# A change to a kernel

A Trainium2 kernel in raw Bass. Each change is traced through the code before it is run; then its result is given, and at the end why.

## The inputs

The reference program's inputs, by name, type and shape:

~~~text
x: float32 [8, 512, 2048]
ctx_4096: float32 [8, 512, 2048]
mask_Bx1x4096_ff1: float32 [8, 1, 2048]
g_xattn: float32 [1]
g_ffn: float32 [1]
L0_xattn_Wq: float32 [256, 512]
L0_xattn_bq: float32 [256]
L0_xattn_Wk: float32 [256, 512]
L0_xattn_bk: float32 [256]
L0_xattn_Wv: float32 [256, 512]
L0_xattn_bv: float32 [256]
L0_xattn_Wo: float32 [512, 256]
L0_xattn_bo: float32 [512]
L0_ffn_router_weight: float32 [64, 2048]
L0_ffn_router_bias: float32 [64]
L0_ffn_expert_bias: float32 [64, 2048]
~~~

## The kernel

This version passes the check below. Parts that the changes do not touch are left out, as marked.

~~~python
from contextlib import ExitStack
import concourse.bass as bass
from concourse import mybir
F32 = mybir.dt.float32
F32R = mybir.dt.float32r
BF16 = mybir.dt.bfloat16
F16 = mybir.dt.float16
ALU = mybir.AluOpType
ACT = mybir.ActivationFunctionType
AX = mybir.AxisListType
NB, D, S = 8, 512, 2048
DT = D // 128
E = 256
H, DH = 8, 32
W = 128
U = 256
NU = S // U
SB = S // 128
NX = 64
EPS = 1e-5
SHIFT = 9.0
BIG = 1e9
QSCALE = 1.0 / float(DH) ** 0.5
def bf16_parts(v):
    import numpy as np
    parts, rest = [], np.float32(v)
    for _ in range(3):
        bits = np.array([rest], np.float32).view(np.uint32)
        bits = (bits + 0x7FFF + ((bits >> 16) & 1)) & np.uint32(0xFFFF0000)
        p = bits.view(np.float32)[0]
        parts.append(float(p))
        rest = np.float32(rest - p)
    return parts
SLOTS = dict(z32=-22, z_hi=-19, z_lo=-18, q=-16, q_hi=-14, q_lo=-13, k=-13, k32=-11, k_hi=-10, k_lo=-9, mk=-22, rows=-20, v=-8, v32=-7, v1=-6, vr=-5, v2=-4, v3=-3, S=0, top=1, exp=2, PT=3, pt_hi=4, pt_lo=5, PV=6, on=7, gelu=39, g2=40, OT=42, ot_hi=43, ot_lo=44, WO=45, x1=46, WO_gap=2, bn2=49, norm2=26, R0=29, R_gap=17, h=0, hT=2, ht_hi=3, ht_lo=4, R=5, L=5, LT=6, c_top=7, c_exp=8, c_w=9, wT=11, wt_hi=12, wt_lo=13, xa=10, mix=14, x2=15, bn1=70, norm1=103)
SIDE = dict(z_lo="gpsimd", k_lo="gpsimd", vr="gpsimd", v3="gpsimd")
class Queues:
    def __init__(self, make):
        self.make, self.sems, self.count = make, {}, {}
        self.list = {e: [] for e in ("sync", "scalar", "vector", "gpsimd", "tensor")}
        self.seen = {e: {} for e in self.list}
    def op(self, eng, sem, fn, *waits, inc=1):
        if sem not in self.sems:
            self.sems[sem], self.count[sem] = self.make(sem), 0
        for name, n in waits:
            if self.seen[eng].get(name, 0) < n:
                self.seen[eng][name] = n
                self.list[eng].append(("wait", name, n))
        self.count[sem] += inc
        self.list[eng].append(("do", fn, sem, inc))
        return sem, self.count[sem]
    def wait(self, eng, *waits):
        for name, n in waits:
            if self.seen[eng].get(name, 0) < n:
                self.seen[eng][name] = n
                self.list[eng].append(("wait", name, n))
    def play(self, eng, e):
        for it in self.list[eng]:
            if it[0] == "wait":
                e.wait_ge(self.sems[it[1]], it[2])
            else:
                it[1](e).then_inc(self.sems[it[2]], it[3])
def gated_block_kernel(nc, x, ctx, mask, g_x, g_f, wqT, wkT, wvT, woT, bq, bk, bv, bo, wrT, rb, eb, out):
    with ExitStack() as st:
        def sb(name, shape, dt=F32):
            return st.enter_context(nc.sbuf_tensor(name, shape, dt))
        def pb(name):
            return st.enter_context(nc.psum_tensor(name, [128, 512], F32))
        Q = Queues(lambda n: st.enter_context(nc.semaphore("s_" + n)))
        op = Q.op
        X = [sb(f"X{i}", [128, DT, S]) for i in range(2)]
        wqk_hi = sb("wqk_hi", [128, DT, 2 * E], F32R)
        wqk_lo = sb("wqk_lo", [128, DT, 2 * E], F32R)
        wv = sb("wv", [128, DT, E])
        wo_hi = sb("wo_hi", [128, 2, D], F32R)
        wo_lo = sb("wo_lo", [128, 2, D], F32R)
        wr2 = sb("wr2", [128, SB, 2 * NX], F32R)
        eb2 = sb("eb2", [128, S], F32R)
        kz_hi = [sb(f"kz_hi{i}", [128, 2, 4, U], F32R) for i in range(2)]
        kz_lo = [sb(f"kz_lo{i}", [128, 2, 4, U], F32R) for i in range(2)]
        z32 = sb("z32", [128, DT, U])
        z_hi = sb("z_hi", [128, DT, U], F32R)
        z_lo = sb("z_lo", [128, DT, U], F32R)
        cx = [sb(f"cx{i}", [128, DT, W]) for i in range(3)]
        q_hi = [sb(f"q_hi{i}", [128, 2, U], F32R) for i in range(2)]
        q_lo = [sb(f"q_lo{i}", [128, 2, U], F32R) for i in range(2)]
        k32 = sb("k32", [128, 2, U])
        k_hi = sb("k_hi", [128, 2, U], F32R)
        k_lo = sb("k_lo", [128, 2, U], F32R)
        NP = 2
        P32 = [sb(f"P32_{i}", [128, 4, W]) for i in range(NP)]
        pt_hi = [sb(f"pt_hi{i}", [128, 4, W], F16) for i in range(2)]
        pt_lo = [sb(f"pt_lo{i}", [128, 4, W], F16) for i in range(2)]
        NV = 3
        NRW = 5
        LATER = -6
        v32 = sb("v32", [128, H, DH])
# ... lines 97 to 99 left out
        ot_hi = sb("ot_hi", [128, 2, U], F32R)
        ot_lo = sb("ot_lo", [128, 2, U], F32R)
        hc = [sb(f"hc{i}", [128, 2, U]) for i in range(2)]
        ht_hi = sb("ht_hi", [128, 2, U], F32R)
        ht_lo = sb("ht_lo", [128, 2, U], F32R)
        rows = [sb(f"rows{i}", [128, U], BF16) for i in range(NRW)]
        mk = [sb(f"mk{i}", [128, U]) for i in range(2)]
# ... lines 107 to 110 left out
        cst = sb("cst", [128, 24])
        bvb = sb("bvb", [128, E])
        rbb = sb("rbb", [128, NX])
# ... lines 114 to 116 left out
        bn2 = sb("bn2", [128, DT, 4, 6])
        mv2 = sb("mv2", [128, DT, 2])
# ... lines 119 to 122 left out
        L = sb("L", [128, U])
        lg = sb("lg", [128, 2, NX])
        lr = sb("lr", [128, 2, NX])
        ex = sb("ex", [128, 2, NX])
        w2 = sb("w2", [128, 2, 2 * NX])
        t8 = sb("t8", [128, 2, 8])
        sc = sb("sc", [128, 2, 8])
        wt_hi = sb("wt_hi", [128, 2, 128], F32R)
        wt_lo = sb("wt_lo", [128, 2, 128], F32R)
        half = sb("half", [128, DT])
        NR = 6
        ring = [pb(f"ring{i}") for i in range(NR)]
        idle = [(i, ()) for i in range(NR)]
        PO = pb("PO")
        PR = pb("PR")
        def take():
            assert idle, "no bank: its readers are queued too late"
            i, w = idle.pop(0)
            return i, ring[i], w
        def give(i, *readers):
            idle.append((i, readers))
        def mm(*parts):
            def fn(e):
                for o, a, b, s0, s1 in parts:
                    last = e.matmul(o, a, b, start=s0, stop=s1)
                return last
            return fn
        def tr(*parts):
            def fn(e):
                for o, a, i in parts:
                    last = e.transpose(o, a, i)
                return last
            return fn
        def f32(ap):
            return ap.bitcast(F32)
        BQ, BK, TG, TF, SH, M05 = 0, 2, 4, 5, 6, 7
        stage = X[1]
        wst = stage[:, 0, :].rearrange("p (k n) -> p k n", k=DT)
        def load(sem, dst, src, *waits):
            return op("sync", sem, lambda e: e.dma_start(dst, src), *waits, inc=16)
        xv = x.rearrange("b (t p) s -> b t p s", p=128)
        ov = out.rearrange("b (t p) s -> b t p s", p=128)
        cv = ctx.rearrange("b (t p) s -> b p t s", p=128)
        mflat = mask.rearrange("b o s -> (b o) s")
        load("w_x", cst[:, TG:TG + 1], g_x[None, :].to_broadcast([128, 1]))
        load("w_x", cst[:, TF:TF + 1], g_f[None, :].to_broadcast([128, 1]))
        load("w_x", cst[:, BQ:BQ + 2], bq)
        t_small = load("w_x", cst[:, BK:BK + 2], bk)
        x_in = [[load(f"x0_{t}", X[0][:, t, :], xv[0, t]) for t in range(DT)]]
        load("w_qk", wst[:, :, 0:E], wqT.rearrange("(k p) n -> p k n", p=128))
        t_qk = load("w_qk", wst[:, :, E:2 * E], wkT.rearrange("(k p) n -> p k n", p=128))
        t_wv = load("w_v", wv[:], wvT.rearrange("(k p) n -> p k n", p=128))
        t_bv = load("w_v", bvb[:], bv[None, :].to_broadcast([128, E]))
        mT = stage[:, 1, 0:128]
        t_mT = load("w_mT", mT, mflat.rearrange("b (w i) -> (b w) i", i=128))
        mneg = stage[:, 1, 640:768]
        wost = stage[:, 1, 1024:2048].rearrange("p (k n) -> p k n", k=2)
        t_wo = load("w_o", wost, woT.rearrange("(k p) n -> p k n", p=128))
        bost = stage[0:6, 2, 0:512]
        t_bo = load("w_bo", bost, bo[None, :].to_broadcast([6, D]))
        t_rb = load("w_rb", rbb[:], rb[None, :].to_broadcast([128, NX]))
        wrst = stage[:, 3, 0:1024].rearrange("p (k n) -> p k n", k=SB)
        t_wr = load("w_r", wrst, wrT.rearrange("(k p) n -> p k n", p=128))
        def G(sem, fn, *w):
            return op("gpsimd", sem, fn, *w)
        def V(sem, fn, *w):
            return op("vector", sem, fn, *w)
        def A(sem, fn, *w):
            return op("scalar", sem, fn, *w)
        def Z(sem, fn, *w):
            return op(SIDE[sem], sem, fn, *w)
        def T(sem, fn, *w):
            return op("tensor", sem, fn, *w)
        a = G("g_set", lambda e: e.memset(ident[:], 0.0))
        t_id = G("g_set", lambda e: e.affine_select(out=ident[:], in_=ident[:], compare_op=ALU.not_equal, fill=1.0,
                                                   base=0, pattern=[[-1, 128]], channel_multiplier=1), a)
        b = G("g_set", lambda e: e.memset(id2[:], 0.0))
        b = G("g_set", lambda e: e.affine_select(out=id2[:], in_=id2[:], compare_op=ALU.not_equal, fill=1.0,
                                                 base=0, pattern=[[-1, NX]], channel_multiplier=1), b)
        t_id2 = G("g_set", lambda e: e.affine_select(out=id2[:], in_=id2[:], compare_op=ALU.not_equal, fill=1.0,
                                                     base=-NX, pattern=[[-1, NX]], channel_multiplier=1), b)
        G("g_set", lambda e: e.memset(half[:], -0.5))
        t_cst = G("g_set", lambda e: e.memset(cst[:, SH:SH + 1], SHIFT))
        t_vone = [G("g_set", lambda e, i=i, k=k: e.memset(vp[i][k][:, :, DH:DH + 1], 1.0 if k == 0 else 0.0))
                  for i in range(NV) for k in range(3)][-1]
        a = V("v_set", lambda e: e.memset(ones3[:], 1.0))
        bz = V("v_set", lambda e: e.memset(bo6[:], 0.0))
        for i in range(NRW):
            t_rz = V("v_set", lambda e, i=i: e.memset(rows[i][:], 0.0))
        a = G("g_set", lambda e: e.affine_select(out=ones3[:], in_=ones3[:], compare_op=ALU.is_ge, fill=0.0,
                                                 base=-6, pattern=[[0, 128]], channel_multiplier=1), a)
        t_ones3 = G("g_set", lambda e: e.affine_select(out=ones3[:], in_=ones3[:], compare_op=ALU.is_ge, fill=0.0,
                                                       base=8, pattern=[[0, 128]], channel_multiplier=-1), a)
        for i in range(2):
            G("g_kz", lambda e, i=i: e.memset(f32(kz_hi[i][:]), 0.0))
            t_kz0 = G("g_kz", lambda e, i=i: e.memset(f32(kz_lo[i][:]), 0.0))
        t_tg = A("a_set", lambda e: e.activation(cst[:, TG:TG + 2], cst[:, TG:TG + 2], ACT.Tanh), t_small)
        t_bq = V("v_set", lambda e: e.tensor_scalar(cst[:, BQ:BQ + 2], cst[:, BQ:BQ + 2], QSCALE, None, ALU.mult), t_small)
        def stats1(b, t, r, xin):
            return V("bn1", lambda e: e.bn_stats(bnst[:, t, r, :], X[b % 2][:, t, r * 512:(r + 1) * 512]), xin)
        def norm1(b, last, free):
            l = ln1[b % 2]
            for t in range(DT):
                v = V("bn1a", lambda e, t=t: e.bn_aggr(mv[:, t, :], bnst[:, t, :, :].rearrange("p a c -> p (a c)")), last, free)
            V("bn1b", lambda e: e.tensor_scalar(l[:, 0, :], mv[:, :, 0], -1.0, None, ALU.mult), v)
            v = V("bn1b", lambda e: e.tensor_scalar(l[:, 1, :], mv[:, :, 1], EPS, None, ALU.add))
            return G("rstd1", lambda e: e.tensor_tensor(l[:, 2, :], l[:, 1, :], half[:], ALU.pow), v)
        for t in range(DT):
            for r in range(4):
                last = stats1(0, t, r, x_in[0][t])
        n1 = {0: norm1(0, last, t_cst)}
        V("v_w", lambda e: e.tensor_scalar(wst[:, :, 0:E], wst[:, :, 0:E], QSCALE, None, ALU.mult), t_qk)
        a = V("v_w", lambda e: e.tensor_copy(wqk_hi[:, :, E:2 * E], wst[:, :, E:2 * E]))
        a = V("v_w", lambda e: e.tensor_copy(wqk_hi[:, :, 0:E], wst[:, :, 0:E]), a)
        t_wqk = V("v_w", lambda e: e.tensor_tensor(wqk_lo[:], wst, f32(wqk_hi[:]), ALU.subtract), a)
        tgr = stage[:, 1, 128:256]
        keep = stage[:, 1, 256:640].bitcast(BF16).rearrange("p (k i) -> p k i", k=6)
        rows_d = nc.dram_tensor("rows_d", (9, 128, 128), BF16, kind="Internal").ap()
        V("v_m", lambda e: e.tensor_scalar(tgr, mT, cst[:, TG:TG + 1], None, ALU.mult), t_mT, t_tg)
        a = V("v_m", lambda e: e.tensor_scalar(mneg, mT, 0.0, 1.0, ALU.is_gt, ALU.subtract))
        for k, part in enumerate(bf16_parts(BIG)):
            V("v_m", lambda e, k=k, part=part: e.tensor_scalar(keep[:, 3 + k, :], mneg, part, None, ALU.mult), a)
        a = V("v_m", lambda e: e.tensor_copy(keep[:, 0, :], tgr), a)
        a = V("v_m", lambda e: e.tensor_tensor(tgr, tgr, keep[:, 0, :], ALU.subtract), a)
        a = V("v_m", lambda e: e.tensor_copy(keep[:, 1, :], tgr), a)
        a = V("v_m", lambda e: e.tensor_tensor(keep[:, 2, :], tgr, keep[:, 1, :], ALU.subtract), a)
        for k0, src in ((0, keep[:, 0:2, :]), (2, keep[:, 0:3, :]), (5, keep[:, 0:1, :]), (6, keep[:, 3:6, :])):
            n = src.shape[1]
            t_keep = load("rows_d", rows_d[k0:k0 + n].rearrange("k p i -> p k i"), src, a)
        i, bank, w = take()
        a = T("setT", lambda e, bank=bank: e.transpose(bank[:, 0:128], mT, ident[:]), t_mT, t_id, *w)
        t_tgm = V("v_m", lambda e, bank=bank: e.tensor_scalar(tgm[:], bank[:, 0:128], cst[:, TG:TG + 1], None, ALU.mult), a, t_tg)
        give(i, t_tgm)
        def load_rows(u):
            free = (st_["WO", u - NRW, 1],) if u >= NRW else (t_keep, t_rz)
            st_["rows", u] = load(f"rows{u % NRW}", rows[u % NRW][0:9, :],
                                  rows_d[:, 2 * u:2 * u + 2, :].rearrange("k w i -> k (w i)"), *free)
        xin = {0: x_in[0]}
        st_ = {}
        def load_ctx(p):
            b, w = divmod(p, S // W)
            i = p % 3
            free = (st_["v", p - 3],) if p >= 3 else ()
            st_["cx", p] = load(f"cx{i}", cx[i][:], cv[b][:, :, w * W:(w + 1) * W], *free)
        def load_mask(u):
            b, c = divmod(u, NU)
            i = u % 2
            free = (st_["k32", u - 2],) if u >= 2 else ()
            t = load(f"mk{i}", mk[i][:], mflat[b:b + 1, c * U:(c + 1) * U].to_broadcast([128, U]), *free)
            st_["mk", u] = G("mk01", lambda e: e.tensor_scalar(mk[i][:], mk[i][:], 0.0, None, ALU.is_gt), t)
        def z_full(u):
            b, c = divmod(u, NU)
            l = ln1[b % 2]
            free = (st_["z_lo", u - 1],) if u else ()
            for t in range(DT):
                z = G("z32", lambda e, t=t: e.tensor_scalar(z32[:, t, :], X[b % 2][:, t, c * U:(c + 1) * U],
                                                            l[:, 0, t:t + 1], l[:, 2, t:t + 1], ALU.add, ALU.mult),
                      n1[b], *free)
            st_["z32", u] = z
        def z_high(u):
            free = (st_["qk", u - 1, 1, 1],) if u else ()
            st_["z_hi", u] = A("z_hi", lambda e: e.activation(z_hi[:], z32[:], ACT.Copy), st_["z32", u], *free)
        def z_low(u):
            free = (st_["qk", u - 1, 1, 1],) if u else ()
            st_["z_lo", u] = Z("z_lo", lambda e: e.tensor_tensor(z_lo[:], z32[:], f32(z_hi[:]), ALU.subtract),
                               st_["z_hi", u], *free)
        def project(u, kind, m):
            if m == 0:
                st_["qkb", u, kind] = take()
            i, bank, w = st_["qkb", u, kind]
            parts = []
            n = 0
            for t in range(DT):
                cols = slice(kind * E + m * 128, kind * E + (m + 1) * 128)
                for a_, z_ in ((wqk_hi, z_hi), (wqk_lo, z_hi), (wqk_hi, z_lo)):
                    parts.append((bank[:, m * U:(m + 1) * U], a_[:, t, cols], z_[:, t, :], n == 0, n == 3 * DT - 1))
                    n += 1
            st_["qk", u, kind, m] = T("qk", mm(*parts), st_["z_hi", u], st_["z_lo", u], t_wqk, *w)
        def q_high(u):
            i, bank, _ = st_["qkb", u, 0]
            free = (st_["S", 4 * (u - 2) + 3],) if u >= 2 else ()
            for m in range(2):
                st_["q_hi", u] = A("q_hi", lambda e, m=m: e.activation(
                    q_hi[u % 2][:, m, :], bank[:, m * U:(m + 1) * U], ACT.Identity, bias=cst[:, BQ + m:BQ + m + 1]),
                    st_["qk", u, 0, 1], t_bq, *free)
        def q_low(u):
            i, bank, _ = st_["qkb", u, 0]
            free = (st_["S", 4 * (u - 2) + 3],) if u >= 2 else ()
            for m in range(2):
                l = V("q_lo", lambda e, m=m: e.scalar_tensor_tensor(
                    out=q_lo[u % 2][:, m, :], in0=bank[:, m * U:(m + 1) * U], scalar=cst[:, BQ + m:BQ + m + 1],
                    in1=f32(q_hi[u % 2][:, m, :]), op0=ALU.add, op1=ALU.subtract), st_["q_hi", u], t_bq, *free)
            give(i, l)
            st_["q", u] = (st_["q_hi", u], l)
        def k_full(u):
            i, bank, _ = st_["qkb", u, 1]
            free = (st_["k_lo", u - 1],) if u else ()
            for m in range(2):
                v = V("k32", lambda e, m=m: e.scalar_tensor_tensor(
                    out=k32[:, m, :], in0=bank[:, m * U:(m + 1) * U], scalar=cst[:, BK + m:BK + m + 1], in1=mk[u % 2][:],
                    op0=ALU.add, op1=ALU.mult), st_["qk", u, 1, 1], st_["mk", u], *free)
            give(i, v)
            st_["k32", u] = v
        def k_spread(u, n, src, dst, tok):
            free = (st_["S", 4 * (u - 2) + 3],) if u >= 2 else (t_kz0,)
            for g in range(4):
                q = load(f"kz{u % 2}_{n}", f32(dst[32 * g:32 * g + 32, :, g, :]), f32(src[32 * g:32 * g + 32, :, :]),
                         tok, *free)
            st_["kz", u, n] = q
        def k_high(u):
            free = (st_["kz", u - 1, 0],) if u else ()
            h = A("k_hi", lambda e: e.activation(k_hi[:], k32[:], ACT.Copy), st_["k32", u], *free)
            st_["k_hi", u] = h
            k_spread(u, 0, k_hi, kz_hi[u % 2], h)
        def k_low(u):
            free = (st_["kz", u - 1, 1],) if u else ()
            l = Z("k_lo", lambda e: e.tensor_tensor(k_lo[:], k32[:], f32(k_hi[:]), ALU.subtract), st_["k_hi", u],
                  st_["k32", u], *free)
            st_["k_lo", u] = l
            k_spread(u, 1, k_lo, kz_lo[u % 2], l)
        def v_mm(p):
            i, bank, w = take()
            c = cx[p % 3]
            st_["v", p] = T("v", mm(*[(bank[:, 0:E], c[:, k, :], wv[:, k, :], k == 0, k == DT - 1) for k in range(DT)]),
                            st_["cx", p], t_wv, *w)
            st_["vb", p] = i, bank
            if p + 3 < 2 * TU:
                load_ctx(p + 3)
        def v_full(p):
            i, bank = st_["vb", p]
            prev = (st_["v3", p - 1],) if p else ()
            a = V("v32", lambda e: e.tensor_tensor(v32[:], bank[:, 0:E].rearrange("p (h d) -> p h d", h=H),
                                                   bvb[:].rearrange("p (h d) -> p h d", h=H), ALU.add),
                  st_["v", p], t_bv, *prev)
            give(i, a)
            st_["v32", p] = a
        def v_1(p):
            free = (st_["PV", 2 * (p - NV) + 1],) if p >= NV else (t_vone,)
            st_["v1", p] = A("v1", lambda e: e.activation(vp[p % NV][0][:, :, 0:DH], v32[:], ACT.Copy), st_["v32", p], *free)
        def v_r(p):
            st_["vr", p] = Z("vr", lambda e: e.tensor_tensor(v32[:], v32[:], vp[p % NV][0][:, :, 0:DH], ALU.subtract),
                             st_["v1", p], st_["v32", p])
        def v_2(p):
            st_["v2", p] = A("v2", lambda e: e.activation(vp[p % NV][1][:, :, 0:DH], v32[:], ACT.Copy), st_["vr", p])
        def v_3(p):
            st_["v3", p] = Z("v3", lambda e: e.tensor_tensor(vp[p % NV][2][:, :, 0:DH], v32[:], vp[p % NV][1][:, :, 0:DH],
                                                             ALU.subtract), st_["v2", p], st_["vr", p], st_["v1", p])
        def scores(s):
# ... lines 371 to 381 left out
            st_["Sb", s] = i, o
        def top(s):
            i, o = st_["Sb", s]
            m = mx[:, s % 4, :]
            v = V("mx", lambda e: e.tensor_reduce(m, o, AX.X, ALU.max), st_["S", s])
            free = (st_["PT", s - NP],) if s >= NP else ()
            v = V("sub", lambda e: e.tensor_tensor(P32[s % NP][:], o, m.unsqueeze(2).to_broadcast([128, 4, W]),
                                                   ALU.subtract), v, *free)
            give(i, v)
            st_["sub", s] = v
        def expo(s):
            P = P32[s % NP]
            st_["exp", s] = A("exp", lambda e: e.activation(P[:], P[:], ACT.Exp, bias=cst[:, SH:SH + 1]), st_["sub", s], t_cst)
        def turn_p(s):
            i, bank, fr = take()
            P = P32[s % NP]
            st_["PT", s] = T("PT", tr(*[(bank[:, h * W:(h + 1) * W], P[:, h, :], ident[:]) for h in range(4)]),
                             st_["exp", s], t_id, *fr)
            st_["PTb", s] = i, bank[:].rearrange("p (h j) -> p h j", h=4)
        def p_high(s):
            i, o = st_["PTb", s]
            free = (st_["PV", s - 2],) if s >= 2 else ()
            st_["pt_hi", s] = A("pt_hi", lambda e: e.activation(pt_hi[s % 2][:], o, ACT.Copy), st_["PT", s], *free)
        def p_low(s):
            i, o = st_["PTb", s]
            free = (st_["PV", s - 2],) if s >= 2 else ()
            l = V("pt_lo", lambda e: e.tensor_tensor(pt_lo[s % 2][:], o, pt_hi[s % 2][:], ALU.subtract),
                  st_["pt_hi", s], *free)
            give(i, l)
            st_["pt_lo", s] = l
# ... lines 412 to 426 left out
        def divide(p):
            o = PO[:, 0:H * (DH + 1)].rearrange("p (h d) -> p h d", h=H)
            u, w = divmod(p, 2)
            r = rc[:, p % 2, :].unsqueeze(2)
            v = V("rc", lambda e: e.reciprocal(r, o[:, :, DH:DH + 1]), st_["PV", 2 * p + 1])
            od = o32[u % 4][:, w, :].rearrange("p (h d) -> p h d", h=H)
            free = (st_["OT", u - 4],) if u >= 4 else ()
            st_["on", p] = V("on", lambda e: e.tensor_tensor(od, o[:, :, 0:DH], r.to_broadcast([128, H, DH]), ALU.mult),
                             v, *free)
        def gelu(u):
            o = oo[u // 2 % 2]
            st_["gelu", u] = st_["gelu", u + 1] = A("gelu", lambda e: e.activation(o[:], o[:], ACT.Gelu),
                                                    st_["on", 2 * u + 3])
        def scale_o(u):
            o = o32[u % 4]
            for w in range(2):
                p = 2 * u + w
                st_["g2", u] = G("g2", lambda e, w=w, p=p: e.tensor_scalar(o[:, w, :], o[:, w, :], tgm[:, p:p + 1], None,
                                                                          ALU.mult), st_["gelu", u], t_tgm)
        def turn_o(u):
            i, bank, fr = take()
            st_["OT", u] = T("OT", tr(*[(bank[:, m * U + w * W:m * U + (w + 1) * W],
                                         o32[u % 4][:, w, m * 128:(m + 1) * 128], ident[:])
                                        for m in range(2) for w in range(2)]), st_["g2", u], t_id, *fr)
            st_["OTb", u] = i, bank[:].rearrange("p (m i) -> p m i", m=2)
        def o_high(u):
            i, o = st_["OTb", u]
            free = (st_["WO", u - 1, 1],) if u else ()
            st_["ot_hi", u] = A("ot_hi", lambda e: e.activation(ot_hi[:], o, ACT.Copy), st_["OT", u], *free)
        def o_low(u):
            i, o = st_["OTb", u]
            free = (st_["WO", u - 1, 1],) if u else ()
            l = V("ot_lo", lambda e: e.tensor_tensor(ot_lo[:], o, f32(ot_hi[:]), ALU.subtract), st_["ot_hi", u], *free)
            give(i, l)
            st_["ot_lo", u] = l
        def project_out(u, j):
            b, c = divmod(u, NU)
            i, bank, fr = take()
            parts = []
            for n in range(2):
                t = 2 * j + n
                o = bank[:, n * U:(n + 1) * U]
                cols = slice(t * 128, (t + 1) * 128)
                parts.append((o, bo6[:, cols], rows[u % NRW][:], True, False))
                for m in range(2):
                    for q_, (a, z) in enumerate(((wo_hi, ot_hi), (wo_lo, ot_hi), (wo_hi, ot_lo))):
                        parts.append((o, a[:, m, cols], z[:, m, :], False, m == 1 and q_ == 2))
            st_["WO", u, j] = T("WO", mm(*parts), st_["ot_hi", u], st_["ot_lo", u], st_["rows", u], t_bo6, t_wos, *fr)
            st_["WOb", u, j] = i, bank[:].rearrange("p (n i) -> p n i", n=2)
        def add_x(u, j):
            b, c = divmod(u, NU)
            i, o = st_["WOb", u, j]
            xs = X[b % 2][:, 2 * j:2 * j + 2, c * U:(c + 1) * U]
            v = V("x1", lambda e: e.tensor_tensor(xs, xs, o, ALU.add), st_["WO", u, j])
            give(i, v)
            st_["x1", u, j] = v
        def stats2(b, r):
            for t in range(DT):
                st_["bn2", b] = V("bn2", lambda e, t=t: e.bn_stats(bn2[:, t, r, :], X[b % 2][:, t, r * 512:(r + 1) * 512]),
                                  st_["x1", b * NU + 2 * r + 1, 1], *((st_["mv2", b - 1],) if b else ()))
        def norm2(b):
            for t in range(DT):
                v = V("mv2", lambda e, t=t: e.bn_aggr(mv2[:, t, :], bn2[:, t, :, :].rearrange("p a c -> p (a c)")),
                      st_["bn2", b])
            st_["mv2", b] = v
            free = (st_["ac", b - 1, 1],) if b else ()
            V("ln2", lambda e: e.tensor_scalar(ln2[:, 0, :], mv2[:, :, 0], -1.0, None, ALU.mult), v, *free)
            v = V("ln2", lambda e: e.tensor_scalar(ln2[:, 1, :], mv2[:, :, 1], EPS, None, ALU.add))
            st_["ln2", b] = G("rstd2", lambda e: e.tensor_tensor(ln2[:, 2, :], ln2[:, 1, :], half[:], ALU.pow), v)
        def r_full(b, j, c):
            n = (b * 2 + j) * NU + c
            free = (st_["hT", n - 2],) if n >= 2 else ()
            for q_ in range(2):
                t = 2 * j + q_
                st_["h", n] = G("h", lambda e, q_=q_, t=t: e.tensor_scalar(
                    hc[n % 2][:, q_, :], X[b % 2][:, t, c * U:(c + 1) * U], ln2[:, 0, t:t + 1], ln2[:, 2, t:t + 1],
                    ALU.add, ALU.mult), st_["ln2", b], *free)
        def r_turn(b, j, c):
            n = (b * 2 + j) * NU + c
            i, bank, fr = take()
            st_["hT", n] = T("hT", tr(*[(bank[:, a * U + q_ * 128:a * U + (q_ + 1) * 128],
                                         hc[n % 2][:, q_, a * 128:(a + 1) * 128], ident[:])
                                        for a in range(2) for q_ in range(2)]), st_["h", n], t_id, *fr)
            st_["hTb", n] = i, bank[:].rearrange("p (a i) -> p a i", a=2)
        def r_high(b, j, c):
            n = (b * 2 + j) * NU + c
            i, o = st_["hTb", n]
            free = (st_["R", n - 1],) if n else ()
            st_["ht_hi", n] = A("ht_hi", lambda e: e.activation(ht_hi[:], o, ACT.Copy), st_["hT", n], *free)
        def r_low(b, j, c):
            n = (b * 2 + j) * NU + c
            i, o = st_["hTb", n]
            free = (st_["R", n - 1],) if n else ()
            l = V("ht_lo", lambda e: e.tensor_tensor(ht_lo[:], o, f32(ht_hi[:]), ALU.subtract), st_["ht_hi", n], *free)
            give(i, l)
            st_["ht_lo", n] = l
        def r_mm(b, j, c):
            n = (b * 2 + j) * NU + c
            parts = []
            for a in range(2):
                for q_, z in enumerate((ht_hi, ht_lo)):
                    parts.append((PR[:, 0:U], wr2[:, 2 * c + a, :], z[:, a, :], c == 0 and a == 0 and q_ == 0,
                                  c == NU - 1 and a == 1 and q_ == 1))
            free = (st_["L", b * 2 + j - 1],) if c == 0 and n else ()
            st_["R", n] = T("R", mm(*parts), st_["ht_hi", n], st_["ht_lo", n], t_wrs, *free)
        def c_logits(b, j):
            n = b * 2 + j
            free = (st_["LT", n - 1],) if n else ()
            st_["L", n] = A("L", lambda e: e.activation(L[:], PR[:, 0:U], ACT.Copy), st_["R", n * NU + NU - 1], *free)
        def c_turn(b, j):
            n = b * 2 + j
            i, bank, fr = take()
            st_["LT", n] = T("LT", mm(*[(bank[:, q_ * NX:(q_ + 1) * NX], L[:, q_ * 128:(q_ + 1) * 128], id2[:], True, True)
                                        for q_ in range(2)]), st_["L", n], t_id2, *fr)
            st_["LTb", n] = i, bank[:, 0:2 * NX].rearrange("p (q x) -> p q x", q=2)
        def c_top(b, j):
            n = b * 2 + j
            i, o = st_["LTb", n]
# ... lines 545 to 555 left out
            st_["sel", n] = V("top", lambda e: e.tensor_tensor(lr[:], lr[:], lg[:], ALU.not_equal), v3)
        def c_exp(b, j):
            n = b * 2 + j
            for q_ in range(2):
                st_["ex", n] = A("ex", lambda e, q_=q_: e.activation(ex[:, q_, :], lg[:, q_, :], ACT.Exp,
                                                                     bias=sc[:, q_, 0:1], accum_out=sc[:, q_, 1:2]),
                                 st_["neg", n], *((st_["w2", n - 1],) if n else ()))
        def c_weights(b, j):
            n = b * 2 + j
            free = (st_["wT", n - 1],) if n else ()
            v3 = V("top", lambda e: e.tensor_tensor(ex[:], ex[:], lr[:], ALU.mult), st_["ex", n], st_["sel", n])
            v4 = V("top", lambda e: e.reciprocal(sc[:, :, 3:4], sc[:, :, 1:2]))
            v3 = V("top", lambda e: e.tensor_reduce(sc[:, :, 2:3], ex[:], AX.X, ALU.add), v3)
            v4 = V("top", lambda e: e.tensor_scalar(sc[:, :, 4:5], sc[:, :, 3:4], cst[:, TF:TF + 1], None, ALU.mult), v4, t_tg)
# ... lines 570 to 574 left out
            v6 = V("top", lambda e: e.tensor_tensor(sc[:, :, 5:6], sc[:, :, 2:3], sc[:, :, 4:5], ALU.mult), v3, v4)
            v6 = V("top", lambda e: e.tensor_tensor(sc[:, :, 5:6], sc[:, :, 5:6], ln2[:, 2, 2 * j:2 * j + 2].unsqueeze(2),
                                                    ALU.mult), v6, st_["ln2", b])
            V("top", lambda e: e.tensor_scalar(sc[:, :, 6:7], sc[:, :, 5:6], 1.0, None, ALU.add), v6)
            st_["ac", b, j] = V("top", lambda e: e.tensor_tensor(sc[:, :, 7:8], sc[:, :, 5:6],
                                                                 ln2[:, 0, 2 * j:2 * j + 2].unsqueeze(2), ALU.mult), v6)
        def w_turn(b, j):
            n = b * 2 + j
            i, bank, fr = take()
            st_["wT", n] = T("wT", tr(*[(bank[:, q_ * 128:(q_ + 1) * 128], w2[:, q_, :], ident[:]) for q_ in range(2)]),
                             st_["w2", n], t_id, *fr)
            st_["wTb", n] = i, bank[:, 0:256].rearrange("p (q t) -> p q t", q=2)
        def w_high(b, j):
            n = b * 2 + j
            i, o = st_["wTb", n]
            free = (st_["mix", n - 1],) if n else ()
            st_["wt_hi", n] = A("wt_hi", lambda e: e.activation(wt_hi[:], o, ACT.Copy), st_["wT", n], *free)
        def w_low(b, j):
            n = b * 2 + j
            i, o = st_["wTb", n]
            free = (st_["mix", n - 1],) if n else ()
            l = V("wt_lo", lambda e: e.tensor_tensor(wt_lo[:], o, f32(wt_hi[:]), ALU.subtract), st_["wt_hi", n], *free)
            give(i, l)
            st_["wt_lo", n] = l
        def scale_x(b, t):
            j, q_ = divmod(t, 2)
            xs = X[b % 2][:, t, :]
            st_["xa", b, t] = G("xa", lambda e: e.tensor_scalar(xs, xs, sc[:, q_, 6:7], sc[:, q_, 7:8], ALU.mult, ALU.add),
                                st_["ac", b, j], st_["h", (b * 2 + j) * NU + NU - 1])
        def mix(b, t, c):
            n, q_ = b * 2 + t // 2, t % 2
            i, bank, fr = take()
            cols = slice(c * 512, (c + 1) * 512)
            st_["mix", n] = T("mix", mm((bank[:], wt_hi[:, q_, :], eb2[:, cols], True, False),
                                        (bank[:], wt_lo[:, q_, :], eb2[:, cols], False, True)),
                              st_["wt_hi", n], st_["wt_lo", n], t_ebs, *fr)
            st_["mixb", b, t, c] = i, bank, st_["mix", n]
        def add_mix(b, t, c):
            i, bank, tok = st_["mixb", b, t, c]
            xs = X[b % 2][:, t, c * 512:(c + 1) * 512]
            v = V("x2", lambda e: e.tensor_tensor(xs, xs, bank[:], ALU.add), tok, st_["xa", b, t])
            give(i, v)
            if c == 3:
                st_["out", b, t] = load(f"out{t}", ov[b, t], X[b % 2][:, t, :], v)
                if b + 2 < NB:
                    xin.setdefault(b + 2, []).append(
                        load(f"x{b % 2}_{t}", X[b % 2][:, t, :], xv[b + 2, t], st_["out", b, t]))
        def input_stats(b, t, r):
            st_["s1", b] = stats1(b, t, r, xin[b][t])
        def input_norm(b):
            n1[b] = norm1(b, st_["s1", b], n1[b - 1])
        TU = NB * NU
        plan = []
        def at(slot, fn, *args, late=0):
            plan.append((slot, late, len(plan), fn, args))
        C = SLOTS
        for u in range(TU):
            o = 16 * u
            at(o + C["rows"], load_rows, u)
            at(o + C["z32"], z_full, u)
            at(o + C["z_hi"], z_high, u)
            at(o + C["z_lo"], z_low, u)
            for m in range(2):
                at(o + C["q"] + m, project, u, 0, m)
                at(o + C["k"] + m, project, u, 1, m)
            at(o + C["q_hi"], q_high, u)
            at(o + C["q_lo"], q_low, u)
            at(o + C["k32"], k_full, u)
            at(o + C["k_hi"], k_high, u)
            at(o + C["k_lo"], k_low, u)
            if u >= 2:
                at(o + C["mk"], load_mask, u)
            for w in range(2):
                p = 2 * u + w
                for n, (d, f) in enumerate((("v", v_mm), ("v32", v_full), ("v1", v_1), ("vr", v_r), ("v2", v_2), ("v3", v_3))):
                    at(o + 8 * w + C[d], f, p)
                at(o + 8 * w + 4 + C["on"], divide, p)
            for k in range(4):
                s = 4 * u + k
                for d, f in (("S", scores), ("top", top), ("exp", expo), ("PT", turn_p), ("pt_hi", p_high),
                             ("pt_lo", p_low), ("PV", weigh)):
                    at(o + 4 * k + C[d], f, s)
            if u % 2 == 0:
                at(o + C["gelu"], gelu, u)
            if u % 2:
                o -= 8
            for d, f in (("g2", scale_o), ("OT", turn_o), ("ot_hi", o_high), ("ot_lo", o_low)):
                at(o + C[d], f, u)
            for j in range(2):
                at(o + C["WO"] + C["WO_gap"] * j, project_out, u, j)
                at(o + C["x1"] + C["WO_gap"] * j, add_x, u, j)
            if u % 2:
                at(o + C["bn2"], stats2, u // NU, (u % NU) // 2)
        for b in range(NB):
            o = 128 * (b + 1)
            at(o + C["norm2"], norm2, b)
            for j in range(2):
                q = o + C["R0"] + C["R_gap"] * j
                for c in range(NU):
                    for d, f in (("h", r_full), ("hT", r_turn), ("ht_hi", r_high), ("ht_lo", r_low), ("R", r_mm)):
                        at(q + 2 * c + C[d], f, b, j, c)
                q += 16
                for d, f in (("L", c_logits), ("LT", c_turn), ("c_top", c_top), ("c_exp", c_exp), ("c_w", c_weights),
                             ("wT", w_turn), ("wt_hi", w_high), ("wt_lo", w_low)):
                    at(q + C[d], f, b, j)
                for q_ in range(2):
                    at(q + C["xa"] + 3 * q_, scale_x, b, 2 * j + q_)
                    for c in range(4):
                        at(q + C["mix"] + 4 * q_ + c, mix, b, 2 * j + q_, c)
                        at(q + C["x2"] + 4 * q_ + c, add_mix, b, 2 * j + q_, c)
            if b:
                o = 128 * (b - 1)
                for t in range(DT):
                    for r in range(4):
                        at(o + C["bn1"] + 8 * t + 2 * r, input_stats, b, t, r)
                at(o + C["norm1"], input_norm, b)
        for p in range(3):
            load_ctx(p)
        load_mask(0)
        load_mask(1)
        todo = sorted(plan, key=lambda x: x[:3])
        first = [x for x in todo if x[0] < LATER]
        for slot, late, n, fn, args in first:
            fn(*args)
        a = A("a_w", lambda e: e.activation(wo_hi[:], wost, ACT.Copy), t_wo)
        t_wos = V("v_w", lambda e: e.tensor_tensor(wo_lo[:], wost, f32(wo_hi[:]), ALU.subtract), a)
        a = A("a_w", lambda e: e.activation(wr2[:, :, 0:NX], wrst, ACT.Copy), t_wr)
        t_wrs = V("v_w", lambda e: e.tensor_tensor(wr2[:, :, NX:2 * NX], wrst, f32(wr2[:, :, 0:NX]), ALU.subtract), a)
        bp = [stage[0:6, 3, 1024 + 256 * k:1280 + 256 * k].bitcast(BF16) for k in range(3)]
        a = V("v_w", lambda e: e.tensor_copy(bp[0], bost), t_bo)
        a = V("v_w", lambda e: e.tensor_tensor(bost, bost, bp[0], ALU.subtract), a)
        a = V("v_w", lambda e: e.tensor_copy(bp[1], bost), a)
        a = V("v_w", lambda e: e.tensor_tensor(bp[2], bost, bp[1], ALU.subtract), a)
        for r, k in enumerate((0, 0, 1, 1, 0, 2)):
            t_bo6 = load("bo6", bo6[r:r + 1, :], bp[k][r:r + 1, :], a, bz)
        ebst = stage[:, 2, :]
        load("w_eb", ebst[0:NX, :], eb, t_bo6)
        t_eb = load("w_eb", ebst[NX:128, :], eb)
        a = A("a_w", lambda e: e.activation(eb2[:], ebst, ACT.Copy), t_eb)
        t_ebs = V("v_w", lambda e: e.tensor_tensor(eb2[NX:128, :], ebst[NX:128, :], f32(eb2[NX:128, :]), ALU.subtract), a)
        for t in range(DT):
            xin.setdefault(1, []).append(load(f"x1_{t}", X[1][:, t, :], xv[1, t], t_ebs, t_tgm, t_keep, t_wos, t_wrs, t_wqk))
        for slot, late, n, fn, args in todo[len(first):]:
            fn(*args)
        Q.wait("sync", *[st_["out", NB - 1, t] for t in range(DT)])
        block = st.enter_context(nc.Block())
        @block.sync
        def _(e):
            Q.play("sync", e)
        @block.scalar
        def _(e):
            Q.play("scalar", e)
        @block.vector
        def _(e):
            Q.play("vector", e)
        @block.gpsimd
        def _(e):
            Q.play("gpsimd", e)
        @block.tensor
        def _(e):
            Q.play("tensor", e)
def kernel(x, ctx_4096, mask_Bx1x4096_ff1, g_xattn, g_ffn, L0_xattn_Wq, L0_xattn_bq, L0_xattn_Wk, L0_xattn_bk,
# ... lines 737 to 741 left out
    def c(a):
        return np.ascontiguousarray(np.asarray(a))
    arrays = {
        "x": c(x), "ctx": c(ctx_4096), "mask": c(mask_Bx1x4096_ff1), "g_x": c(g_xattn), "g_f": c(g_ffn),
        "wqT": c(np.asarray(L0_xattn_Wq).T), "wkT": c(np.asarray(L0_xattn_Wk).T), "wvT": c(np.asarray(L0_xattn_Wv).T),
        "woT": c(np.asarray(L0_xattn_Wo).T),
        "bq": c(np.asarray(L0_xattn_bq).reshape(2, 128).T), "bk": c(np.asarray(L0_xattn_bk).reshape(2, 128).T),
        "bv": c(L0_xattn_bv), "bo": c(L0_xattn_bo),
        "wrT": c(np.asarray(L0_ffn_router_weight).T), "rb": c(L0_ffn_router_bias), "eb": c(L0_ffn_expert_bias),
    }
    nc = bacc.Bacc("TRN2", target_bir_lowering=False, num_devices=1, dynamic_dma_scratch_size=1024)
    args = [nc.dram_tensor("in_" + n, a.shape, mybir.dt.from_np(a.dtype), kind="ExternalInput").ap()
            for n, a in arrays.items()]
    args.append(nc.dram_tensor("out_y", (NB, D, S), F32, kind="ExternalOutput").ap())
# ... lines 756 to 759 left out
~~~

## The check

Each version is built for the chip and then run in the instruction-level simulator with its race detector on. The run must end, and the outputs must be finite and agree with the reference within bounds. A version can fail by a data race, a semaphore race, a deadlock, NaN or inf, wrong values, a read of memory that it has not written, or a refusal by the build. The simulator fills memory that was never written with NaN and refuses most reads of bytes that still belong to an earlier tile. The race detector takes semaphore waits and drains, with what follows from them, as order. Queue order serves between TensorE's matmuls and transposes, except in the row-tile case below; on another engine it does not order a compute instruction's write after an earlier compute instruction's read, whatever the distance. It also counts as data races, when nothing orders them, two engines on one PSUM bank and 32-partition quadrant, reads included; two matmuls from different row tiles of one tiling mode into one bank and quadrant; and two Pool instructions in which different Q7 cores both read or both write the same 16 partitions, the cores being counted from each operand's start partition. A wait on an engine's compute instruction covers its earlier compute instructions. Most reads of SBUF or PSUM bytes last written under another tensor's name are refused, padding included.

## Change 1, to the kernel above

~~~diff
--- before.py
+++ after.py
@@ -31,7 +31,7 @@
         parts.append(float(p))
         rest = np.float32(rest - p)
     return parts
-SLOTS = dict(z32=-22, z_hi=-19, z_lo=-18, q=-16, q_hi=-14, q_lo=-13, k=-13, k32=-11, k_hi=-10, k_lo=-9, mk=-22, rows=-20, v=-8, v32=-7, v1=-6, vr=-5, v2=-4, v3=-3, S=0, top=1, exp=2, PT=3, pt_hi=4, pt_lo=5, PV=6, on=7, gelu=39, g2=40, OT=42, ot_hi=43, ot_lo=44, WO=45, x1=46, WO_gap=2, bn2=49, norm2=26, R0=29, R_gap=17, h=0, hT=2, ht_hi=3, ht_lo=4, R=5, L=5, LT=6, c_top=7, c_exp=8, c_w=9, wT=11, wt_hi=12, wt_lo=13, xa=10, mix=14, x2=15, bn1=70, norm1=103)
+SLOTS = dict(z32=-22, z_hi=-19, z_lo=-18, q=-16, q_hi=-14, q_lo=-13, k=-13, k32=-11, k_hi=-10, k_lo=-9, mk=-22, mkb=-17, rows=-20, v=-8, v32=-7, v1=-6, vr=-5, v2=-4, v3=-3, S=0, top=1, exp=2, PT=3, pt_hi=4, pt_lo=5, PV=6, on=7, gelu=39, g2=40, OT=42, ot_hi=43, ot_lo=44, WO=45, x1=46, WO_gap=2, bn2=49, norm2=26, R0=29, R_gap=17, h=0, hT=2, ht_hi=3, ht_lo=4, R=5, L=5, LT=6, c_top=7, c_exp=8, c_w=9, wT=11, wt_hi=12, wt_lo=13, xa=10, mix=14, x2=15, bn1=70, norm1=103)
 SIDE = dict(z_lo="gpsimd", k_lo="gpsimd", vr="gpsimd", v3="gpsimd")
 class Queues:
     def __init__(self, make):
@@ -164,25 +164,6 @@
         ov = out.rearrange("b (t p) s -> b t p s", p=128)
         cv = ctx.rearrange("b (t p) s -> b p t s", p=128)
         mflat = mask.rearrange("b o s -> (b o) s")
-        load("w_x", cst[:, TG:TG + 1], g_x[None, :].to_broadcast([128, 1]))
-        load("w_x", cst[:, TF:TF + 1], g_f[None, :].to_broadcast([128, 1]))
-        load("w_x", cst[:, BQ:BQ + 2], bq)
-        t_small = load("w_x", cst[:, BK:BK + 2], bk)
-        x_in = [[load(f"x0_{t}", X[0][:, t, :], xv[0, t]) for t in range(DT)]]
-        load("w_qk", wst[:, :, 0:E], wqT.rearrange("(k p) n -> p k n", p=128))
-        t_qk = load("w_qk", wst[:, :, E:2 * E], wkT.rearrange("(k p) n -> p k n", p=128))
-        t_wv = load("w_v", wv[:], wvT.rearrange("(k p) n -> p k n", p=128))
-        t_bv = load("w_v", bvb[:], bv[None, :].to_broadcast([128, E]))
-        mT = stage[:, 1, 0:128]
-        t_mT = load("w_mT", mT, mflat.rearrange("b (w i) -> (b w) i", i=128))
-        mneg = stage[:, 1, 640:768]
-        wost = stage[:, 1, 1024:2048].rearrange("p (k n) -> p k n", k=2)
-        t_wo = load("w_o", wost, woT.rearrange("(k p) n -> p k n", p=128))
-        bost = stage[0:6, 2, 0:512]
-        t_bo = load("w_bo", bost, bo[None, :].to_broadcast([6, D]))
-        t_rb = load("w_rb", rbb[:], rb[None, :].to_broadcast([128, NX]))
-        wrst = stage[:, 3, 0:1024].rearrange("p (k n) -> p k n", k=SB)
-        t_wr = load("w_r", wrst, wrT.rearrange("(k p) n -> p k n", p=128))
         def G(sem, fn, *w):
             return op("gpsimd", sem, fn, *w)
         def V(sem, fn, *w):
@@ -193,6 +174,46 @@
             return op(SIDE[sem], sem, fn, *w)
         def T(sem, fn, *w):
             return op("tensor", sem, fn, *w)
+        st_ = {}
+        def load_ctx(p):
+            b, w = divmod(p, S // W)
+            i = p % 3
+            free = (st_["v", p - 3],) if p >= 3 else ()
+            st_["cx", p] = load(f"cx{i}", cx[i][:], cv[b][:, :, w * W:(w + 1) * W], *free)
+        def load_mask(u):
+            b, c = divmod(u, NU)
+            i = u % 2
+            free = (st_["k32", u - 2],) if u >= 2 else ()
+            st_["mkl", u] = load(f"mk{i}", mk[i][:], mflat[b:b + 1, c * U:(c + 1) * U].to_broadcast([128, U]), *free)
+        def mask_bits(u):
+            i = u % 2
+            st_["mk", u] = G("mk01", lambda e: e.tensor_scalar(mk[i][:], mk[i][:], 0.0, None, ALU.is_gt), st_["mkl", u])
+        load("w_x", cst[:, TG:TG + 1], g_x[None, :].to_broadcast([128, 1]))
+        load("w_x", cst[:, TF:TF + 1], g_f[None, :].to_broadcast([128, 1]))
+        load("w_x", cst[:, BQ:BQ + 2], bq)
+        t_small = load("w_x", cst[:, BK:BK + 2], bk)
+        x_in = [[load(f"x0_{t}", X[0][:, t, :], xv[0, t]) for t in range(DT)]]
+        for u in range(2):
+            load_mask(u)
+        load("w_qk", wst[:, :, 0:E], wqT.rearrange("(k p) n -> p k n", p=128))
+        t_qk = load("w_qk", wst[:, :, E:2 * E], wkT.rearrange("(k p) n -> p k n", p=128))
+        t_wv = load("w_v", wv[:], wvT.rearrange("(k p) n -> p k n", p=128))
+        t_bv = load("w_v", bvb[:], bv[None, :].to_broadcast([128, E]))
+        mT = stage[:, 1, 0:128]
+        t_mT = load("w_mT", mT, mflat.rearrange("b (w i) -> (b w) i", i=128))
+        mneg = stage[:, 1, 640:768]
+        for p in range(3):
+            load_ctx(p)
+        wost = stage[:, 1, 1024:2048].rearrange("p (k n) -> p k n", k=2)
+        t_wo = load("w_o", wost, woT.rearrange("(k p) n -> p k n", p=128))
+        bost = hc[0][0:6].rearrange("p a n -> p (a n)")
+        t_bo = load("w_bo", bost, bo[None, :].to_broadcast([6, D]))
+        t_rb = load("w_rb", rbb[:], rb[None, :].to_broadcast([128, NX]))
+        wrst = stage[:, 3, 0:1024].rearrange("p (k n) -> p k n", k=SB)
+        t_wr = load("w_r", wrst, wrT.rearrange("(k p) n -> p k n", p=128))
+        ebst = stage[:, 2, :]
+        load("w_eb", ebst[0:NX, :], eb)
+        t_eb = load("w_eb", ebst[NX:128, :], eb)
         a = G("g_set", lambda e: e.memset(ident[:], 0.0))
         t_id = G("g_set", lambda e: e.affine_select(out=ident[:], in_=ident[:], compare_op=ALU.not_equal, fill=1.0,
                                                    base=0, pattern=[[-1, 128]], channel_multiplier=1), a)
@@ -258,18 +279,6 @@
             st_["rows", u] = load(f"rows{u % NRW}", rows[u % NRW][0:9, :],
                                   rows_d[:, 2 * u:2 * u + 2, :].rearrange("k w i -> k (w i)"), *free)
         xin = {0: x_in[0]}
-        st_ = {}
-        def load_ctx(p):
-            b, w = divmod(p, S // W)
-            i = p % 3
-            free = (st_["v", p - 3],) if p >= 3 else ()
-            st_["cx", p] = load(f"cx{i}", cx[i][:], cv[b][:, :, w * W:(w + 1) * W], *free)
-        def load_mask(u):
-            b, c = divmod(u, NU)
-            i = u % 2
-            free = (st_["k32", u - 2],) if u >= 2 else ()
-            t = load(f"mk{i}", mk[i][:], mflat[b:b + 1, c * U:(c + 1) * U].to_broadcast([128, U]), *free)
-            st_["mk", u] = G("mk01", lambda e: e.tensor_scalar(mk[i][:], mk[i][:], 0.0, None, ALU.is_gt), t)
         def z_full(u):
             b, c = divmod(u, NU)
             l = ln1[b % 2]
@@ -482,12 +491,12 @@
             st_["x1", u, j] = v
         def stats2(b, r):
             for t in range(DT):
-                st_["bn2", b] = V("bn2", lambda e, t=t: e.bn_stats(bn2[:, t, r, :], X[b % 2][:, t, r * 512:(r + 1) * 512]),
-                                  st_["x1", b * NU + 2 * r + 1, 1], *((st_["mv2", b - 1],) if b else ()))
+                st_["bn2", b, r] = V("bn2", lambda e, t=t: e.bn_stats(bn2[:, t, r, :], X[b % 2][:, t, r * 512:(r + 1) * 512]),
+                                  st_["x1", b * NU + 2 * r, 1], st_["x1", b * NU + 2 * r + 1, 1], *((st_["mv2", b - 1],) if b else ()))
         def norm2(b):
             for t in range(DT):
                 v = V("mv2", lambda e, t=t: e.bn_aggr(mv2[:, t, :], bn2[:, t, :, :].rearrange("p a c -> p (a c)")),
-                      st_["bn2", b])
+                      *[st_["bn2", b, r] for r in range(4)])
             st_["mv2", b] = v
             free = (st_["ac", b - 1, 1],) if b else ()
             V("ln2", lambda e: e.tensor_scalar(ln2[:, 0, :], mv2[:, :, 0], -1.0, None, ALU.mult), v, *free)
@@ -495,7 +504,7 @@
             st_["ln2", b] = G("rstd2", lambda e: e.tensor_tensor(ln2[:, 2, :], ln2[:, 1, :], half[:], ALU.pow), v)
         def r_full(b, j, c):
             n = (b * 2 + j) * NU + c
-            free = (st_["hT", n - 2],) if n >= 2 else ()
+            free = (st_["hT", n - 2],) if n >= 2 else (t_bos,)
             for q_ in range(2):
                 t = 2 * j + q_
                 st_["h", n] = G("h", lambda e, q_=q_, t=t: e.tensor_scalar(
@@ -620,9 +629,9 @@
                     xin.setdefault(b + 2, []).append(
                         load(f"x{b % 2}_{t}", X[b % 2][:, t, :], xv[b + 2, t], st_["out", b, t]))
         def input_stats(b, t, r):
-            st_["s1", b] = stats1(b, t, r, xin[b][t])
+            st_["s1", b, t, r] = stats1(b, t, r, xin[b][t])
         def input_norm(b):
-            n1[b] = norm1(b, st_["s1", b], n1[b - 1])
+            n1[b] = norm1(b, [st_["s1", b, t, r] for t in range(DT) for r in range(4)][-1], n1[b - 1])
         TU = NB * NU
         plan = []
         def at(slot, fn, *args, late=0):
@@ -644,6 +653,7 @@
             at(o + C["k_lo"], k_low, u)
             if u >= 2:
                 at(o + C["mk"], load_mask, u)
+            at(o + C["mkb"], mask_bits, u)
             for w in range(2):
                 p = 2 * u + w
                 for n, (d, f) in enumerate((("v", v_mm), ("v32", v_full), ("v1", v_1), ("vr", v_r), ("v2", v_2), ("v3", v_3))):
@@ -688,10 +698,6 @@
                     for r in range(4):
                         at(o + C["bn1"] + 8 * t + 2 * r, input_stats, b, t, r)
                 at(o + C["norm1"], input_norm, b)
-        for p in range(3):
-            load_ctx(p)
-        load_mask(0)
-        load_mask(1)
         todo = sorted(plan, key=lambda x: x[:3])
         first = [x for x in todo if x[0] < LATER]
         for slot, late, n, fn, args in first:
@@ -704,16 +710,13 @@
         a = V("v_w", lambda e: e.tensor_copy(bp[0], bost), t_bo)
         a = V("v_w", lambda e: e.tensor_tensor(bost, bost, bp[0], ALU.subtract), a)
         a = V("v_w", lambda e: e.tensor_copy(bp[1], bost), a)
-        a = V("v_w", lambda e: e.tensor_tensor(bp[2], bost, bp[1], ALU.subtract), a)
+        t_bos = a = V("v_w", lambda e: e.tensor_tensor(bp[2], bost, bp[1], ALU.subtract), a)
         for r, k in enumerate((0, 0, 1, 1, 0, 2)):
             t_bo6 = load("bo6", bo6[r:r + 1, :], bp[k][r:r + 1, :], a, bz)
-        ebst = stage[:, 2, :]
-        load("w_eb", ebst[0:NX, :], eb, t_bo6)
-        t_eb = load("w_eb", ebst[NX:128, :], eb)
         a = A("a_w", lambda e: e.activation(eb2[:], ebst, ACT.Copy), t_eb)
         t_ebs = V("v_w", lambda e: e.tensor_tensor(eb2[NX:128, :], ebst[NX:128, :], f32(eb2[NX:128, :]), ALU.subtract), a)
         for t in range(DT):
-            xin.setdefault(1, []).append(load(f"x1_{t}", X[1][:, t, :], xv[1, t], t_ebs, t_tgm, t_keep, t_wos, t_wrs, t_wqk))
+            xin.setdefault(1, []).append(load(f"x1_{t}", X[1][:, t, :], xv[1, t], t_ebs, t_bo6, t_tgm, t_keep, t_wos, t_wrs, t_wqk))
         for slot, late, n, fn, args in todo[len(first):]:
             fn(*args)
         Q.wait("sync", *[st_["out", NB - 1, t] for t in range(DT)])
~~~

### Trace

1. The hunks, in order.
 - SLOTS gains `mkb=-17`.
 - The first block of `load(...)` calls moves below the definitions of G, V, A, Z and T. `st_`, `load_ctx` and `load_mask` move up. `load_mask` loses its Pool op, which becomes `mask_bits`. Loads of mk 0 and 1 now follow `x0_*`, and loads of cx 0..2 follow `w_mT`.
 - `bost` moves from `stage[0:6, 2, 0:512]` to `hc[0][0:6]`. The two `w_eb` loads into `stage[:, 2, :]` move to the start and lose their wait on `t_bo6`.
 - `stats2` and `norm2` use keys `("bn2", b, r)`, with an added wait on x1 of the even u.
 - `r_full` waits on `t_bos` for n < 2.
 - `input_stats` and `input_norm` use keys `("s1", b, t, r)`.
 - `mask_bits` is planned for every u. The old initial calls go. `t_bos` is named, and the `x1_t` loads also wait on `t_bo6`.

2. Names at trace time. `load_mask(0)` and `(1)` use `mk`, `mflat`, `NU`, `load` and `st_`, all set above. With u < 2, `free` is empty. `load_ctx(0..2)` uses `cx` and `cv`; p < 3 gives empty `free`. `load` takes dst and src as arguments, so the outer loop names `u` and `p` are not captured late. `mask_bits` closes over its own `i`. `t_bos` is assigned before the second batch. The first `r_full` is at slot 128 + 29 = 157, far beyond LATER = -6, so the name is bound.

3. Does each `mask_bits` find its load, and each `k_full` its bits? u=0: mkb at -17, in the first batch; load early; k32 at -11. u=1: mkb at -1, in the second batch; k32 at 5. u=2: load at 10, mkb at 15, k32 at 21. u=63: load 986, mkb 991, k32 997. `st_["k32", u-2]`, which the load needs, was emitted at 16u-43. Every key exists when read.

4. Races on mk. `mk01` waits `("mk0", 16)` for u=0. `k_full(0)` reads mk[0] after waiting on `st_["mk", 0]`. The load of u=2 waits on k32(0), so both its write and its increment to 32 come after Pool's wait for 16. The same holds at 32, 48 and onward. Neither a data race nor an ambiguous wait arises. On Pool the neighbours of the same u are z_lo (-18) and k_lo (-9), which touch other buffers. All start at partition 0, so each Q7 core keeps its own 16 partitions.

5. Could the later Pool op close a cycle? Each wait in `op` names a token already counted, hence an instruction emitted earlier. Each queue plays in emission order. All edges point backward in emission order, so no cycle can form. `mask_bits` takes no ring bank, so the take/give sequence is unchanged.

6. `hc[0]` as staging. The shape is [128, 2, 256]; six partitions flattened give [6, 512] fp32, which fits `bo[None, :].to_broadcast([6, D])`. `bp[k]` is 256 fp32 words viewed as 512 bf16, so the shapes agree. Both operands of the subtractions start at partition 0, in the same quadrant. The first copy waits `t_bo`. The two later touches of `bost` wait on the previous one through `a`. The last reader is the op named `t_bos`.

7. Who next touches `hc[0]`? `r_full` with n=0 writes it on Pool, with `free = (t_bos,)`. That `v_w` count covers Vector's earlier ops, and through `t_bo` the DMA write. The bo6 DMAs read `bp[k]`, in stage row 3, not `bost`. `r_turn(0)` reads hc[0] only after both h ops wrote all 2×256 columns on 128 partitions. n=2 waits hT(0). No stale bytes are read, and the tensor name is the same throughout.

8. Stage row 2 with `ebst` early. Row 0 holds wst. Row 1 holds mT 0:128, tgr 128:256, keep 256:640, mneg 640:768 and wost 1024:2048. Row 3 holds wrst 0:1024 and bp 1024:1792. Row 2 is therefore ebst alone once bost is gone. Both loads feed one semaphore; `t_eb` is 32, the full count for the two. The eb2 copy waits for it, and `t_ebs` waits on that copy.

9. Waits that left with the removed `t_bo6` on `w_eb`. That wait also kept `x1_3` from overwriting bp while the bo6 DMAs read it. The new `x1_t` loads list `t_bo6` directly, 6×16 = 96. The remaining rows are held: wst by t_wqk, keep by t_keep (64, the last of four loads), mT's transpose by t_tgm, wost by t_wos, wrst by t_wrs and ebst by t_ebs. Closed.

10. Transitive order lost by moving loads ahead. Formerly the mk and cx loads stood behind the rows_d loads, which wait for `v_m`, so Pool and TensorE inherited Vector's setup order. Does anything lean on it? `z_full` waits n1[0], Pool's own rstd1, which waited bn1b. The `half` memset is covered because Vector waited `t_cst` before bn1a. `scale_o` waits t_tgm. TensorE names t_id, t_id2, t_wqk, t_wv, t_bo6, t_wos, t_wrs and t_ebs at each use. `load_rows` names t_keep and t_rz. BK in `k_full` is covered by Vector's earlier wait on t_small for t_bq. `v_1` names t_vone and `k_spread` names t_kz0. Scores, weigh and c_top are partly left out; their uses of ones3 and rbb cannot be checked.

11. `w_v` is waited at 16 with two loads sharing it. The Trainium skill, on DMA and descriptors, warns that two in-flight DMAs sharing a semaphore can fill each other's count. Does the move widen this? Issue order among w_v's two loads and cx is still wv, bv, cx0. TensorE still waits on cx first and t_wv second. The old `v_m` wait on sync gave no protection that is now lost. The exposure equals that of the checked version.

12. bn2. For b=0, r=3: x1(6,1) is at 96+48 = 144, x1(7,1) at 104+48 = 152, bn2 at 104+49 = 153 and norm2 at 154. For r=0: x1(0,1) at 48, bn2 at 57. All four keys exist at norm2, and the additional waits are on Vector's own earlier ops. No printed line still reads `("bn2", b)`.

13. s1. For b=1, t=3, r=3: slot 70+24+6 = 100, norm1 at 103. The list's last element is the token with the highest bn1 count, so its wait covers all sixteen bn_stats.

14. Weighing. No fault was found in the printed lines. The riskiest new access is Pool's write of `hc[0]` over the bias staging, closed by `else (t_bos,)`. Next is `x1_3` over bp, closed by the added `t_bo6`. The residual risk is order once inherited from the late cx and mk loads inside unseen lines. The forecast is that the version passes.

Verdict before the run: it passes the check (chance of passing: 91 in 100).

### Result

The version passed the check.

## Why change 1 passed

A near version failed with a data race:

~~~text
RaceCondition: Single-core race (core 0)
WRITE(X1) without proper synchronization with prior op READ(X1) that updates s_bo6 to 16, but this WRITE only waited on s_bo6 >= 0. Both are SDMA packets (numbered per (queue, engine) ring, over the whole run, in the order their producers registered them): prior is packets on HWDGE queue of SP (qSPDynamicHW) engines 0,1,2,3,4,5,6,7,8,9,10,11,12,13,14,15 (#38 on engine 0); current is packets on HWDGE queue of SP (qSPDynamicHW) engines 0,1,2,3,4,5,6,7,8,9,10,11,12,13,14,15 (#47 on engine 0): the two DMAs spray these bytes over their engines differently (or the simulator does not know which engin [cut]
[cut]
~~~

From that version to this one:

~~~diff
--- before.py
+++ after.py
@@ -492,10 +492,10 @@
         def stats2(b, r):
             for t in range(DT):
-                st_["bn2", b] = V("bn2", lambda e, t=t: e.bn_stats(bn2[:, t, r, :], X[b % 2][:, t, r * 512:(r + 1) * 512]),
-                                  st_["x1", b * NU + 2 * r + 1, 1], *((st_["mv2", b - 1],) if b else ()))
+                st_["bn2", b, r] = V("bn2", lambda e, t=t: e.bn_stats(bn2[:, t, r, :], X[b % 2][:, t, r * 512:(r + 1) * 512]),
+                                  st_["x1", b * NU + 2 * r, 1], st_["x1", b * NU + 2 * r + 1, 1], *((st_["mv2", b - 1],) if b else ()))
         def norm2(b):
             for t in range(DT):
                 v = V("mv2", lambda e, t=t: e.bn_aggr(mv2[:, t, :], bn2[:, t, :, :].rearrange("p a c -> p (a c)")),
-                      st_["bn2", b])
+                      *[st_["bn2", b, r] for r in range(4)])
             st_["mv2", b] = v
             free = (st_["ac", b - 1, 1],) if b else ()
@@ -630,7 +630,7 @@
                         load(f"x{b % 2}_{t}", X[b % 2][:, t, :], xv[b + 2, t], st_["out", b, t]))
         def input_stats(b, t, r):
-            st_["s1", b] = stats1(b, t, r, xin[b][t])
+            st_["s1", b, t, r] = stats1(b, t, r, xin[b][t])
         def input_norm(b):
-            n1[b] = norm1(b, st_["s1", b], n1[b - 1])
+            n1[b] = norm1(b, [st_["s1", b, t, r] for t in range(DT) for r in range(4)][-1], n1[b - 1])
         TU = NB * NU
         plan = []
@@ -717,5 +717,5 @@
         t_ebs = V("v_w", lambda e: e.tensor_tensor(eb2[NX:128, :], ebst[NX:128, :], f32(eb2[NX:128, :]), ALU.subtract), a)
         for t in range(DT):
-            xin.setdefault(1, []).append(load(f"x1_{t}", X[1][:, t, :], xv[1, t], t_ebs, t_tgm, t_keep, t_wos, t_wrs, t_wqk))
+            xin.setdefault(1, []).append(load(f"x1_{t}", X[1][:, t, :], xv[1, t], t_ebs, t_bo6, t_tgm, t_keep, t_wos, t_wrs, t_wqk))
         for slot, late, n, fn, args in todo[len(first):]:
             fn(*args)
~~~

The change removes `t_bo6` from the first `w_eb` load. In the kernel above, that wait sat on the sync queue ahead of every `x1_t` load. It kept X[1] from being refilled while the six bo6 DMAs still read `bp[k]`, which is `stage[0:6, 3, 1024:1792]` of X[1]. With `w_eb` issued first, `t_ebs` says nothing about bo6.

The line that keeps the version right is `load(f"x1_{t}", ..., t_ebs, t_bo6, t_tgm, ...)`, which waits for s_bo6 at 6×16 = 96.

In this line the near version lacks only `t_bo6`. Its other differences, the bn2 and s1 keys and waits, concern only Vector's own earlier ops and do not touch this fault. Its message reports a WRITE(X1) against a READ(X1) "that updates s_bo6 to 16", with the write having "only waited on s_bo6 >= 0". The reader is the first bo6 load, from `bp[0]`. The writer is likely `x1_3`, the only `x1_t` load that covers stage row 3; the printed part does not name it.

The deciding rule is in the DMA skill page: nothing orders DMAs across the 16 engines, even when they share an issuing queue. Within one queue of one engine, a completed later descriptor does mean that the earlier ones have finished reading, so the message turns on the two DMAs spraying these bytes differently over their engines. The Vector waits do not help, because Vector had not waited for the bo6 loads by `t_ebs`, directly or through another engine or load.

The bias staging in `hc[0]` is held separately by `(t_bos,)`.

The trace in hindsight. The forecast was right. Step 9 decided it: it names `bp`, the removed wait and the added `t_bo6` at 96.

Step 6 is false in "The two later touches of `bost`": three later ops touch it, the in-place subtraction, the copy to `bp[1]` and the subtraction into `bp[2]`. All three are chained through `a`, so its conclusion stands.

Step 10 left scores, weigh and c_top open. The pass settles for the simulator that no order lost with the late cx and mk loads was needed there. Step 11's shared `w_v` count at 16 is not settled for a chip by the pass; there it is not run.

To carry over. When a DMA is moved earlier and drops its wait, list the later loads on that queue that relied on it, and check that each one overwriting a staging area waits for the DMAs that read it.
